# A change to a kernel

A Trainium2 kernel in Tile for eight cores. Each change is traced through the code before it is run; then its result is given, and at the end why.

## The inputs

From the reference program:

~~~python
kernel_name = 'mk_xattn_ffn_d1_seqx_r4_8e1ab7'
~~~

The reference program's inputs, by name, type and shape, before any split over the cores:

~~~text
x: bfloat16 [64, 256, 256]
ctx_1024: bfloat16 [64, 120, 256]
L0_xattn_Wq: bfloat16 [256, 256]
L0_xattn_bq: bfloat16 [256]
L0_xattn_Wk: bfloat16 [256, 256]
L0_xattn_bk: bfloat16 [256]
L0_xattn_Wv: bfloat16 [256, 256]
L0_xattn_bv: bfloat16 [256]
L0_xattn_ln_gamma: bfloat16 [256]
L0_xattn_ln_beta: bfloat16 [256]
L0_ffn_gate_w: bfloat16 [16, 256]
L0_ffn_expert_w: bfloat16 [16, 256, 256]
L0_ffn_expert_b: bfloat16 [16, 256]
~~~

## The kernel

This version passes the check below.

~~~python
import numpy as np
import ml_dtypes
import concourse.bass as bass
from concourse import mybir
from concourse.libnrt import PhysicalAddress, get_dma_mask_from_physical, logical_to_physical_core_id
BF = mybir.dt.bfloat16
F16 = mybir.dt.float16
F32 = mybir.dt.float32
I32 = mybir.dt.int32
U16 = mybir.dt.uint16
ACT = mybir.ActivationFunctionType
ALU = mybir.AluOpType
AX = mybir.AxisListType
PE = mybir.EngineType.PE
AE = mybir.EngineType.Activation
NB = 8
D = 256
E = 16
CHUNKS = ((0, 1), (2, 3), (4, 5), (6,), (7,))
CAPS = {1: 80, 2: 128}
SPLITS = {1: ((0, 516),), 2: ((0, 528), (528, 498))}
TMAX = 512
AB, CB = 5, 3
XS = 3 * TMAX
def input_shard_spec():
    s = ("core_a", "core_b", "hbm")
    return {"x": (s, None, None), "ctx_1024": (s, None, None)}
def _consts():
    bf = ml_dtypes.bfloat16
    o = np.arange(128)
    ident = np.eye(128)
    mask = 64.0 * (o[:, None] // 16 == o[None, :] // 16)
    vtri = -1.0 * (o[:, None] >= o[None, :])
    return np.concatenate([ident, mask, vtri], axis=1).astype(bf)
def _consts32():
    o = np.arange(128)
    rep = 1.0 * (o[:, None] % 16 == o[None, :] % 16)
    grp = 1.0 * (o[:, None] // 16 == np.arange(8)[None, :])
    tie = np.tile(np.arange(16) * 2.0**-20, (128, 1))
    return np.concatenate([rep, grp, tie], axis=1).astype(np.float32)
def _consts16():
    o = np.arange(128)
    i16 = np.tile(np.arange(16), (128, 1))
    i64 = np.tile(np.arange(64), (128, 1))
    tok = o[:, None] + 128 * (np.arange(8)[None, :] // 2)
    return np.concatenate([i16, i64, tok], axis=1).astype(np.float16)
HOP = 0.2
JIT = {15: 1.4, 16: 1.6, 28: 2.16, 29: -1.17, 35: -4.35, 42: 2.88, 44: -2.71}
WARM = (0.6, 24, 0.3)
PAR = {'key': 0.01, 'att': -0.278, 'ln': 0.738, 'front': 0.449, 'route': -2.32, 'exp': 0.351, 'comb': 4.77, 'tight': 0, 'cross': 0.07}
class Driver:
    def __init__(self, slots):
        self.free = dict.fromkeys(("PE", "ACT", "DVE", "POOL"), 0.0)
        self.slots = {k: [(0.0, "")] * n for k, n in slots.items()}
        self.ev = {}
        self.streams = []
    def add(self, rank, gen):
        self.streams.append([rank + JIT.get(len(self.streams), 0), gen, None, False])
    def ready(self, req):
        kind = req[0]
        if kind == "wait":
            toks = [self.ev.get(k) for k in req[1]]
            return None if any(t is None for t in toks) else toks
        if kind == "acq":
            have = self.slots[req[1]]
            if len(have) < req[2]:
                return None
            have.sort()
            got, self.slots[req[1]] = have[: req[2]], have[req[2] :]
            return got
        if kind == "rel":
            self.slots[req[1]] += [req[3]] * req[2]
            return [req[3]]
        self.ev[req[1]] = req[2]
        return [req[2]]
    def start(self, req):
        _, eng, cost, deps = req
        t = self.free[eng]
        for d, e in deps:
            t = max(t, d + (HOP if e and e != eng else 0.07))
        return t
    def step(self, st, val):
        try:
            st[2] = st[1].send(val)
            st[3] = True
        except StopIteration:
            st[2] = None
            self.streams.remove(st)
    def run(self):
        for st in list(self.streams):
            self.step(st, None)
        while self.streams:
            moved = True
            while moved:
                moved = False
                for st in sorted(self.streams, key=lambda q: q[0]):
                    while st in self.streams and st[2][0] != "op":
                        got = self.ready(st[2])
                        if got is None:
                            break
                        moved = True
                        self.step(st, got)
            best = None
            for st in self.streams:
                if st[2][0] == "op":
                    t = self.start(st[2])
                    key = (t + PAR['key'] * st[0], st[0])
                    if best is None or key < best[0]:
                        best = (key, t, st)
            if best is None:
                assert not self.streams, [(q[0], q[2]) for q in self.streams]
                break
            _, t, st = best
            _, eng, cost, _ = st[2]
            self.free[eng] = t + cost
            self.step(st, (t + cost, eng))
def op(eng, cost, *deps):
    flat = []
    for d in deps:
        flat += d if isinstance(d, list) else [d]
    return ("op", eng, cost, flat)
def kernel(tc, ins, outs):
    nc = tc.nc
    out = outs[0]
    x, ctx = ins["x"], ins["ctx_1024"]
    groups = [list(range(8))]
    ctab = nc.inline_tensor(_consts(), name="ctab")
    ctab32 = nc.inline_tensor(_consts32(), name="ctab32")
    ctab16 = nc.inline_tensor(_consts16(), name="ctab16")
    with (
        tc.tile_pool(name="land", bufs=1, space=bass.MemoryType.DRAM) as dp,
        tc.sbuf_pool(name="w", bufs=1) as wp,
        tc.sbuf_pool(name="a", bufs=AB) as ap,
        tc.sbuf_pool(name="c", bufs=CB) as cp,
        tc.sbuf_pool(name="b", bufs=3) as bp,
        tc.psum_pool(name="ptr", bufs=2) as ptr,
        tc.psum_pool(name="pg", bufs=6) as pg,
    ):
        idt = wp.tile([128, 128], BF, name="idt")
        cst = wp.tile([128, 256], BF, name="cst")
        ident = idt[:]
        mask = cst[:, 0:128]
        vtri = cst[:, 128:256]
        cmt = wp.tile([128, 2, 256], BF, name="cmt")
        cmat = cmt[:]
        onest = wp.tile([128, 128], BF, name="onest")
        ones = onest[:]
        e0t = wp.tile([128, 128], BF, name="e0t")
        e0 = e0t[:]
        junkw = wp.tile([128, 256], BF, name="junkw")
        nc.vector.memset(junkw[:], 0.0)
        cst32 = wp.tile([128, 128 + 8 + 16], F32, name="cst32")
        cst16 = wp.tile([128, 16 + 64 + 8], F16, name="cst16")
        rep16 = cst32[:, 0:128]
        grp8 = cst32[:, 128:136]
        tie = cst32[:, 136:152]
        i16 = cst16[:, 0:16]
        i64 = cst16[:, 16:80]
        tok = cst16[:, 80:88]
        eps = wp.tile([128, 1], F32, name="eps")
        nc.vector.memset(eps[:], 1e-5)
        zer = wp.tile([128, E * 8], BF, name="zer")
        nc.vector.memset(zer[:], 0.0)
        nc.vector.memset(e0t[:], 0.0)
        nc.vector.memset(e0t[0:1, :], 1.0)
        nc.vector.memset(onest[:], 1.0)
        nc.vector.memset(cmt[:], -1.0 / 256)
        xin = wp.tile([128, NB, 2, D], BF, name="xin")
        cin = wp.tile([120, 2, D], BF, name="cin")
        cT = wp.tile([128, 2, NB * 120], BF, name="cT")
        wkvT = wp.tile([128, 2, 512], BF, name="wkvT")
        wT = wp.tile([128, 2, E * D], BF, name="wT")
        wq = wp.tile([128, 2, D], BF, name="wq")
        wk = wp.tile([128, 2, D], BF, name="wk")
        wv = wp.tile([128, 2, D], BF, name="wv")
        bq = wp.tile([128, 2], BF, name="bq")
        bkv = wp.tile([128, 512], BF, name="bkv")
        nc.vector.memset(bkv[:], 0.0)
        gam = wp.tile([128, D], BF, name="gam")
        bet = wp.tile([128, D], BF, name="bet")
        gw = wp.tile([E, D], BF, name="gw")
        brow = wp.tile([128, E * D], BF, name="brow")
        crows = ctx.rearrange("b t d -> (b t) d")
        erows = ins["L0_ffn_expert_w"].rearrange("e d h -> (e d) h")
        def xload(lo, hi):
            nc.sync.dma_start(out=xin[:, lo:hi], in_=x[lo:hi].rearrange("b (p j) d -> p b j d", j=2))
        nc.sync.dma_start(out=idt[:], in_=ctab[:, 0:128])
        nc.scalar.dma_start(out=wk[:], in_=ins["L0_xattn_Wk"].rearrange("(c p) i -> p c i", p=128))
        nc.sync.dma_start(out=cin[:], in_=ctx[0:2].rearrange("b t d -> t b d"))
        nc.scalar.dma_start(out=wv[:], in_=ins["L0_xattn_Wv"].rearrange("(c p) i -> p c i", p=128))
        nc.scalar.preload_act_table_set("natural_log_exp_and_others")
        xload(0, 1)
        nc.sync.dma_start(out=wq[:], in_=ins["L0_xattn_Wq"].rearrange("(c p) i -> p c i", p=128))
        nc.sync.dma_start(out=cst[:], in_=ctab[:, 128:])
        xload(1, 2)
        nc.gpsimd.dma_start(out=bkv[0:1, 0:256], in_=ins["L0_xattn_bk"].rearrange("(o d) -> o d", o=1))
        nc.gpsimd.dma_start(out=bkv[0:1, 256:512], in_=ins["L0_xattn_bv"].rearrange("(o d) -> o d", o=1))
        nc.gpsimd.dma_start(out=bq[:], in_=ins["L0_xattn_bq"].rearrange("(c p) -> p c", p=128))
        nc.gpsimd.dma_start(out=bet[:], in_=ins["L0_xattn_ln_beta"][:].partition_broadcast(128))
        nc.gpsimd.dma_start(out=gam[:], in_=ins["L0_xattn_ln_gamma"][:].partition_broadcast(128))
        xload(2, 4)
        nc.gpsimd.dma_start(out=gw[:], in_=ins["L0_ffn_gate_w"][:, :])
        nc.gpsimd.dma_start(out=cst32[:], in_=ctab32[:, :])
        nc.gpsimd.dma_start(out=cst16[:], in_=ctab16[:, :])
        for k in range(2):
            nc.sync.dma_start_transpose(out=cT[:, k, 240:960], in_=crows[240:960, k * 128 : (k + 1) * 128])
        xload(4, 8)
        for q in range(4):
            for k in range(2):
                nc.sync.dma_start_transpose(
                    out=wT[:, k, q * 1024 : (q + 1) * 1024], in_=erows[q * 1024 : (q + 1) * 1024, k * 128 : (k + 1) * 128]
                )
        arr = {k: (t, "DMA") for k, t in dict(id=2.3, cin=2.9, wk=2.5, wv=3.3, x0=3.6, cst=4.3, wq=4.1, bkv=4.3, bq=4.4).items()}
        arr.update({k: (t, "DMA") for k, t in dict(x1=4.7, bet=5.0, gam=5.2, x2=6.0, gw=6.0, c32=6.5, c16=7.0, ctx=8.5, x4=9.5, wT=19.0).items()})
        xarr = ["x0", "x1", "x2", "x2"] + ["x4"] * 4
        gwT = wp.tile([128, 2, E], BF, name="gwT")
        wqs = wp.tile([128, 2, D], BF, name="wqs")
        xss, yts, scs, idxds = [], [], [], {}
        for i in range(CB):
            t = wp.tile([128, 1 + E * 8], F32, name=f"sc{i}")
            nc.vector.memset(t[:, 0:1], 0.0)
            scs.append(t)
            t = wp.tile([128, XS], F32, name=f"xs{i}")
            nc.gpsimd.memset(t[:, 2 * TMAX :], 0.0)
            xss.append(t)
            t = wp.tile([128, XS], F32, name=f"yt{i}")
            yts.append(t)
            for nb, n in ((1, 33), (2, 65)):
                t = wp.tile([128, 2, n], U16, name=f"ix{i}{nb}")
                nc.gpsimd.memset(t[:], 0)
                idxds[i, nb] = t
        def prep_kv():
            for i, (t, n) in enumerate(((wk, "wk"), (wv, "wv"))):
                s = yield ("acq", "tr", 1)
                z = yield op("PE", 0.45, s, arr["id"], arr[n])
                pt = ptr.tile([128, 2, 256], BF, name="tr")
                for k in range(2):
                    for c in range(2):
                        nc.tensor.transpose(pt[:, k, c * 128 : (c + 1) * 128], t[:, c, k * 128 : (k + 1) * 128], ident)
                z = yield op("DVE", 0.34, z)
                nc.vector.tensor_copy(wkvT[:, :, i * 256 : (i + 1) * 256], pt[:])
                yield ("rel", "tr", 1, z)
            yield ("set", ("wkv", 0), z)
        def prep_q():
            z = yield op("DVE", 1.2, arr["wq"], arr["bq"])
            st = wp.tile([128, 2], F32, name="wqst")
            nc.vector.reduce_sum(st[:], wq[:], axis=AX.X)
            nc.vector.tensor_tensor(st[:], bq[:], st[:], op=ALU.subtract)
            nc.vector.tensor_scalar(st[:], st[:], 1.0 / 256, None, op0=ALU.mult)
            for c in range(2):
                nc.vector.tensor_scalar(wqs[:, c], wq[:, c], st[:, c : c + 1], 1.0 / 256, op0=ALU.add, op1=ALU.mult)
            yield ("set", ("wqs", 0), z)
        def prep_c():
            z = yield op("DVE", 0.3, arr["id"])
            for c in range(2):
                v = cmt[:, c, c * 128 : (c + 1) * 128]
                nc.vector.tensor_tensor(v, v, ident, op=ALU.add)
            yield ("set", ("cmat", 0), z)
        def warm():
            t = (0.6, "DVE")
            sl = yield ("acq", "g", 1)
            junk = pg.tile([128, 256], F32, name="g")
            while t[0] < WARM[1]:
                t = yield op("PE", 0.107, (max(t[0], WARM[0]), ""), sl)
                nc.tensor.matmul(junk[:], lhsT=e0, rhs=junkw[:], start=True, stop=True)
            yield ("rel", "g", 1, t)
        def prep_b():
            z = yield op("POOL", 1.9)
            nc.gpsimd.memset(brow[:].bitcast(F32), 0.0)
            nc.sync.dma_start(out=brow[0:1, :], in_=ins["L0_ffn_expert_b"].rearrange("(o e) d -> o (e d)", o=1))
        def prep_g():
            s = yield ("acq", "tr", 1)
            z = yield op("PE", 0.2, s, arr["gw"])
            pt = ptr.tile([128, 2, E], BF, name="tr")
            for k in range(2):
                nc.tensor.transpose(pt[:, k, :], gw[:, k * 128 : (k + 1) * 128], ident[0:16, 0:16])
            z = yield op("DVE", 0.1, z)
            nc.vector.tensor_copy(gwT[:], pt[:])
            yield ("rel", "tr", 1, z)
            yield ("set", ("gwT", 0), z)
        res = wp.tile([128, NB, 2, D], BF, name="res")
        every = dp.tile([7, NB, 256, D], BF, name="every", addr_space="Local")
        x1 = res
        redo_sems = [(tc.alloc_semaphore(f"full{c}"), tc.alloc_semaphore(f"done{c}")) for c in range(len(CHUNKS))]
        drv = Driver({"g": 6, "tr": 2})
        ams, lns, hts, lgs, rts, ygs = {}, {}, {}, {}, {}, {}
        def attmat(b):
            if b >= AB:
                yield ("wait", [("front", b - AB)])
            if b < 2:
                s = yield ("acq", "tr", 1)
                t = yield op("PE", 0.2, s, arr["id"], arr["cin"])
                pt = ptr.tile([128, 2, 120], BF, name="tr")
                for k in range(2):
                    nc.tensor.transpose(pt[:, k, :], cin[:, b, k * 128 : (k + 1) * 128], ident[0:120, 0:120])
                t = yield op("ACT", 0.25, t)
                nc.scalar.copy(cT[:, :, b * 120 : (b + 1) * 120], pt[:])
                yield ("rel", "tr", 1, t)
            w = yield ("wait", [("wkv", 0)])
            s = yield ("acq", "g", 1)
            t = yield op("PE", 0.72, s, w, t if b < 2 else arr["ctx"], arr["bkv"])
            kvp = pg.tile([120, 512], F32, name="g")
            for k in range(2):
                nc.tensor.matmul(kvp[:], lhsT=cT[:, k, b * 120 : (b + 1) * 120], rhs=wkvT[:, k, :], start=(k == 0), stop=False)
            nc.tensor.matmul(kvp[:], lhsT=e0[:, 0:120], rhs=bkv[:], start=False, stop=True)
            t = yield op("ACT", 0.48, t)
            kv = bp.tile([120, 512], BF, name="kvs")
            nc.scalar.copy(kv[:], kvp[:])
            yield ("rel", "g", 1, t)
            s = yield ("acq", "g", 1)
            t = yield op("PE", 0.15, s, t)
            bdp = pg.tile([128, 2, 130], F32, name="g")
            bd = bp.tile([128, 2, 128], BF, name="bd")
            rs = ap.tile([128, 2], F32, name="rs")
            rb = ap.tile([128, 2], BF, name="rb")
            for c in range(2):
                nc.tensor.matmul(
                    bdp[:, c, 0:128],
                    lhsT=kv[:, c * 128 : (c + 1) * 128],
                    rhs=kv[:, 256 + c * 128 : 384 + c * 128],
                    start=True,
                    stop=True,
                )
            t = yield op("DVE", 0.48, t)
            for c in range(2):
                nc.vector.scalar_tensor_tensor(
                    bd[:, c], bdp[:, c, 0:128], 1.0, mask, op0=ALU.mult, op1=ALU.mult, accum_out=rs[:, c : c + 1]
                )
            nc.vector.tensor_scalar(rb[:], rs[:], -1.0 / 256, None, op0=ALU.mult)
            w = yield ("wait", [("wqs", 0)])
            t1 = yield op("PE", 0.12, t, w)
            for i in range(2):
                for c in range(2):
                    nc.tensor.matmul(
                        bdp[:, i, 128:129], lhsT=wqs[:, c, i * 128 : (i + 1) * 128], rhs=rb[:, c : c + 1], start=(c == 0), stop=(c == 1)
                    )
            t1 = yield op("DVE", 0.07, t1)
            nm = ap.tile([128, 2], F32, name="nm")
            nc.vector.tensor_copy(nm[:], bdp[:, :, 128])
            yield ("rel", "g", 1, t1)
            s = yield ("acq", "g", 1)
            t = yield op("PE", 0.65, s, t)
            amp = pg.tile([128, 2, D], F32, name="g")
            assert ("cmat", 0) in drv.ev
            for i in range(2):
                nc.tensor.matmul(amp[:, i], lhsT=ident, rhs=cmat[:, i], start=True, stop=False)
                for c in range(2):
                    nc.tensor.matmul(
                        amp[:, i, c * 128 : (c + 1) * 128],
                        lhsT=wqs[:, c, i * 128 : (i + 1) * 128],
                        rhs=bd[:, c],
                        start=False,
                        stop=(c == 1),
                    )
            t = yield op("ACT", 0.36, t, t1)
            am = ap.tile([128, 2, 2, D], BF, name="ams")
            nc.scalar.activation(am[:, 0, 0], amp[:, 0], ACT.Identity, bias=nm[:, 0:1])
            t = yield op("ACT", 0.36, t)
            nc.scalar.activation(am[:, 1, 0], amp[:, 1], ACT.Identity, bias=nm[:, 1:2])
            yield ("rel", "g", 1, t)
            gb = gam[:].unsqueeze(1).to_broadcast([128, 2, D])
            if b < 2:
                t = yield op("DVE", 0.34, t)
                nc.vector.tensor_tensor(am[:, :, 1], am[:, :, 0], gb, op=ALU.mult)
            else:
                t = yield op("POOL", 1.15, t)
                nc.gpsimd.tensor_tensor(am[:, :, 1], am[:, :, 0], gb, op=ALU.mult)
            ams[b] = am
            yield ("set", ("att", b), t)
        def ln1(b):
            if b >= AB:
                yield ("wait", [("front", b - AB)])
            mv = ap.tile([128, 2, 2], F32, name="mv")
            for j in range(2):
                t = yield op("DVE", 0.42, arr[xarr[b]])
                bs = bp.tile([128, 6], F32, name="bs")
                nc.vector.bn_stats(bs[:], xin[:, b, j])
                nc.vector.bn_aggr(mv[:, j], bs[:])
            t = yield op("ACT", 0.28, t)
            rstd = ap.tile([128, 2], F32, name="rstd")
            nc.scalar.activation(rstd[:], mv[:, :, 1], ACT.Ln, bias=eps[:])
            nc.scalar.activation(rstd[:], rstd[:], ACT.Exp, scale=-0.5)
            xh = bp.tile([128, 2, D], BF, name="xh")
            for j in range(2):
                t = yield op("DVE", 0.26, t)
                nc.vector.tensor_scalar(
                    xh[:, j], xin[:, b, j], mv[:, j, 0:1], rstd[:, j : j + 1], op0=ALU.subtract, op1=ALU.mult
                )
            s = yield ("acq", "tr", 1)
            t = yield op("PE", 0.28, t, s)
            pt = ptr.tile([128, 2, 256], BF, name="tr")
            for j in range(2):
                for k in range(2):
                    nc.tensor.transpose(pt[:, k, j * 128 : (j + 1) * 128], xh[:, j, k * 128 : (k + 1) * 128], ident)
            t = yield op("DVE", 0.34, t)
            xhT = ap.tile([128, 2, 256], BF, name="xhT")
            nc.vector.tensor_scalar(xhT[:], pt[:], 1.0, None, op0=ALU.add)
            yield ("rel", "tr", 1, t)
            t1 = yield op("POOL", 1.15, arr[xarr[b]], arr["bet"])
            xb = ap.tile([128, 2, D], BF, name="xb")
            nc.gpsimd.tensor_tensor(xb[:], xin[:, b], bet[:].unsqueeze(1).to_broadcast([128, 2, D]), op=ALU.add)
            lns[b] = (xhT, xb)
            yield ("set", ("ln1", b), t)
            yield ("set", ("xb", b), t1)
        def front(b):
            c, half = [(i, q.index(b)) for i, q in enumerate(CHUNKS) if b in q][0]
            nt = 2 * len(CHUNKS[c])
            w = [("att", b), ("ln1", b), ("xb", b)]
            if b:
                w.append(("s", b - 1))
            if half == 0 and c >= CB:
                w.append(("gath", c - CB))
                w.append(("wgt", c - CB))
            ta, tl, tx = (yield ("wait", w))[:3]
            if half == 0:
                hts[c] = cp.tile([128, TMAX], F32, name="hT")
                lgs[c] = cp.tile([128, 4, E], F32, name="lg")
            hTt, lg = hts[c], lgs[c]
            am, (xhT, xb) = ams[b], lns[b]
            ssq = ap.tile([128, 2, 2], F32, name="ssq")
            sps = []
            sl = yield ("acq", "g", 2)
            ts = []
            for j in range(2):
                t = yield op("PE", 0.55, ta, tl, sl)
                sp = pg.tile([128, 2, D], F32, name="g")
                for k in range(2):
                    nc.tensor.matmul(
                        sp[:].rearrange("p a d -> p (a d)"),
                        lhsT=xhT[:, k, j * 128 : (j + 1) * 128],
                        rhs=am[:, k].rearrange("p a d -> p (a d)"),
                        start=(k == 0),
                        stop=(k == 1),
                    )
                sps.append(sp)
                ts.append(t)
            yield ("set", ("s", b), t)
            for j in range(2):
                t = yield op("ACT", 0.36, ts[j])
                sq = bp.tile([128, D], BF, name="sq")
                nc.scalar.activation(sq[:], sps[j][:, 0], ACT.Square, accum_out=ssq[:, 0, j : j + 1])
            t = yield op("ACT", 0.4, t)
            rst2 = ap.tile([128, 2], F32, name="rst2")
            nc.scalar.activation(rst2[:], ssq[:, 0], ACT.Ln, bias=eps[:], scale=1.0 / 256)
            nc.scalar.activation(rst2[:], rst2[:], ACT.Exp, scale=-0.5)
            sm = ap.tile([128, 2], F32, name="sm")
            t0 = t
            for j in range(2):
                t = yield op("DVE", 0.4, t0, tx)
                nc.vector.scalar_tensor_tensor(
                    x1[:, b, j], sps[j][:, 1], rst2[:, j : j + 1], xb[:, j], op0=ALU.mult, op1=ALU.add, accum_out=sm[:, j : j + 1]
                )
                ts[j] = t
            yield ("rel", "g", 2, t)
            for j in range(2):
                t = yield op("ACT", 0.4, ts[j])
                sq = bp.tile([128, D], BF, name="sq")
                nc.scalar.activation(sq[:], x1[:, b, j], ACT.Square, accum_out=ssq[:, 1, j : j + 1])
            yield op("DVE", 0.15, ts[1])
            mean = ap.tile([128, 2], F32, name="mean")
            nc.vector.tensor_scalar(mean[:], sm[:], 1.0 / 256, None, op0=ALU.mult)
            m2 = ap.tile([128, 2], F32, name="m2")
            nc.vector.tensor_tensor(m2[:], mean[:], sm[:], op=ALU.mult)
            t = yield op("DVE", 0.07, t)
            nc.vector.tensor_tensor(m2[:], ssq[:, 1], m2[:], op=ALU.subtract)
            t = yield op("ACT", 0.4, t)
            rst3 = ap.tile([128, 2], F32, name="rst3")
            nc.scalar.activation(rst3[:], m2[:], ACT.Ln, bias=eps[:], scale=1.0 / 256)
            nc.scalar.activation(rst3[:], rst3[:], ACT.Exp, scale=-0.5)
            h = bp.tile([128, 2, D], BF, name="h")
            for j in range(2):
                t = yield op("DVE", 0.26, t)
                nc.vector.tensor_scalar(h[:, j], x1[:, b, j], mean[:, j : j + 1], rst3[:, j : j + 1], op0=ALU.subtract, op1=ALU.mult)
            sl = yield ("acq", "tr", 1)
            t = yield op("PE", 0.28, t, sl)
            pt = ptr.tile([128, 2, 256], BF, name="tr")
            for j in range(2):
                for k in range(2):
                    nc.tensor.transpose(pt[:, k, j * 128 : (j + 1) * 128], h[:, j, k * 128 : (k + 1) * 128], ident)
            hv = hTt[:].bitcast(BF).rearrange("p (t k) -> p k t", k=2)[:, :, half * 256 : half * 256 + 256]
            t = yield op("ACT", 0.48, t)
            nc.scalar.copy(hv, pt[:])
            yield ("rel", "tr", 1, t)
            sl = yield ("acq", "g", 1)
            w = yield ("wait", [("gwT", 0)])
            t = yield op("PE", 0.15, t, sl, w, arr["c32"])
            lp = pg.tile([128, 2, E], F32, name="g")
            for j in range(2):
                for k in range(2):
                    nc.tensor.matmul(lp[:, j], lhsT=hv[:, k, j * 128 : (j + 1) * 128], rhs=gwT[:, k], start=(k == 0), stop=(k == 1))
            t = yield op("DVE", 0.1, t)
            nc.vector.tensor_tensor(lg[:, 2 * half : 2 * half + 2], lp[:], tie.unsqueeze(1).to_broadcast([128, 2, E]), op=ALU.subtract)
            yield ("rel", "g", 1, t)
            yield ("set", ("front", b), t)
        def route(c):
            par = c % CB
            nb = len(CHUNKS[c])
            NT, TC, T = 2 * nb, 4 * nb, 256 * nb
            NH = 2 * T // 16
            w = [("front", CHUNKS[c][-1])]
            if c >= CB:
                w += [("exp", c - CB), ("comb", c - CB)]
            t = (yield ("wait", w))[0]
            lg, hTt = lgs[c][:, 0:NT], hts[c][:, 0:T]
            t = yield op("DVE", 0.13, t)
            m = cp.tile([128, NT, 2], F32, name=f"m{nb}")
            nc.vector.reduce_max(m[:, :, 0], lg, axis=AX.X)
            t = yield op("DVE", 0.14, t)
            oh = cp.tile([128, E, NT, 2], BF, name=f"oh{nb}")
            ohv = oh[:].rearrange("p e t c -> p t c e")
            nc.vector.tensor_tensor(ohv[:, :, 0], lg, m[:, :, 0:1].to_broadcast([128, NT, E]), op=ALU.is_equal)
            t = yield op("DVE", 0.14, t)
            l2 = cp.tile([128, NT, E], F32, name=f"l2{nb}")
            nc.vector.scalar_tensor_tensor(l2[:], ohv[:, :, 0], -1e30, lg, op0=ALU.mult, op1=ALU.add)
            t = yield op("DVE", 0.13, t)
            nc.vector.reduce_max(m[:, :, 1], l2[:], axis=AX.X)
            t = yield op("DVE", 0.14, t)
            nc.vector.tensor_tensor(ohv[:, :, 1], l2[:], m[:, :, 1:2].to_broadcast([128, NT, E]), op=ALU.is_equal)
            ohf = oh[:].rearrange("p e t c -> p (e t c)")
            sl = yield ("acq", "g", 1)
            tm = t
            t = yield op("PE", 0.15, t, sl)
            ct = pg.tile([128, 2, E * TC], F32, name="g")
            nc.tensor.matmul(ct[:, 0], lhsT=vtri, rhs=ohf, start=True, stop=True)
            nc.tensor.matmul(ct[:, 1], lhsT=ones, rhs=ohf, start=True, stop=True)
            tw = yield op("DVE", 0.2, tm)
            dl = cp.tile([128, NT, E], F32, name=f"dl{nb}")
            nc.vector.tensor_tensor(dl[:], lg, m[:, :, 0:1].to_broadcast([128, NT, E]), op=ALU.subtract)
            d2 = cp.tile([128, NT], F32, name=f"d2{nb}")
            nc.vector.tensor_tensor(d2[:], m[:, :, 1], m[:, :, 0], op=ALU.subtract)
            sc = scs[par]
            t = yield op("DVE", 0.33, t)
            nc.vector.tensor_tensor_scan(sc[:, 1 : 1 + E * TC], ct[:, 1], zer[:, 0 : E * TC], 0.0, op0=ALU.add, op1=ALU.add)
            sti = cp.tile([1, E + 1], I32, name=f"sti{nb}")
            startv = sc[:, 0 : E * TC].rearrange("p (e q) -> p e q", e=E)[:, :, 0]
            t = yield op("DVE", 0.2, t)
            sel = cp.tile([128, E, TC], F32, name=f"sel{nb}")
            selv = sel[:].rearrange("p e q -> p (e q)")
            nc.vector.tensor_tensor(selv, sc[:, 1 : 1 + E * TC], ct[:, 0], op=ALU.add)
            yield ("rel", "g", 1, t)
            tst = yield op("DVE", 0.27, t)
            nc.vector.tensor_copy(sti[:, 0:E], startv[0:1])
            cnt = cp.tile([1, E], F32, name=f"cnt{nb}")
            endv = sc[:, 1 : 1 + E * TC].rearrange("p (e q) -> p e q", e=E)[:, :, TC - 1]
            nc.vector.tensor_tensor(cnt[:], endv[0:1], startv[0:1], op=ALU.subtract)
            nc.vector.reduce_max(sti[:, E : E + 1], cnt[:], axis=AX.X)
            t = yield op("DVE", 0.2, t)
            nc.vector.tensor_tensor(selv, selv, ohf, op=ALU.mult)
            yield op("ACT", 0.25, tw)
            nc.scalar.activation(dl[:], dl[:], ACT.Exp)
            nc.scalar.activation(d2[:], d2[:], ACT.Exp)
            t = yield op("DVE", 0.2, t)
            pos = cp.tile([128, TC], F32, name=f"pos{nb}")
            nc.vector.reduce_sum(pos[:], sel[:].rearrange("p e q -> p q e"), axis=AX.X)
            t = yield op("DVE", 0.24, t)
            pi = cp.tile([128, 3, TC], I32, name=f"pi{nb}")
            nc.vector.tensor_copy(pi[:, 0], pos[:])
            nc.vector.tensor_scalar(pi[:, 1], pi[:, 0], 15, None, op0=ALU.bitwise_and)
            nc.vector.tensor_scalar(pi[:, 2], pi[:, 0], 4, None, op0=ALU.logical_shift_right)
            t = yield op("DVE", 0.2, t)
            ohl = cp.tile([128, TC, 16], F16, name=f"ohl{nb}")
            nc.vector.tensor_tensor(
                ohl[:], i16.unsqueeze(1).to_broadcast([128, TC, 16]), pi[:, 1].unsqueeze(2).to_broadcast([128, TC, 16]), op=ALU.is_equal
            )
            t = yield op("DVE", 0.3 * nb, t)
            ohh = cp.tile([128, TC, NH], F16, name=f"ohh{nb}")
            nc.vector.tensor_tensor(
                ohh[:], i64[:, 0:NH].unsqueeze(1).to_broadcast([128, TC, NH]), pi[:, 2].unsqueeze(2).to_broadcast([128, TC, NH]), op=ALU.is_equal
            )
            t = yield op("DVE", 0.2, t)
            nc.vector.tensor_tensor(ohl[:], ohl[:], tok[:, 0:TC].unsqueeze(2).to_broadcast([128, TC, 16]), op=ALU.mult)
            sl = yield ("acq", "g", 1)
            t = yield op("PE", 0.35, t, sl)
            il = pg.tile([16, NH], F32, name="g")
            for q in range(TC):
                nc.tensor.matmul(il[:], lhsT=ohl[:, q], rhs=ohh[:, q], start=(q == 0), stop=(q == TC - 1))
            t1 = yield op("DVE", 0.14, t)
            prhs = cp.tile([128, 2, NT, 8], F32, name=f"prhs{nb}")
            nc.vector.tensor_tensor(
                prhs[:].rearrange("p c t g -> p t c g"),
                pos[:].rearrange("p (t c) -> p t c", c=2).unsqueeze(3).to_broadcast([128, NT, 2, 8]),
                grp8.unsqueeze(1).unsqueeze(1).to_broadcast([128, NT, 2, 8]),
                op=ALU.mult,
            )
            t = yield op("ACT", 0.1, t)
            ils = cp.tile([16, NH], F32, name=f"ils{nb}")
            nc.scalar.copy(ils[:], il[:])
            yield ("rel", "g", 1, t)
            sl = yield ("acq", "g", 1)
            t = yield op("PE", 0.3, t, sl)
            ip = pg.tile([128, 2, NH], F32, name="g")
            nc.tensor.matmul(ip[:, 0], lhsT=rep16[0:16, :], rhs=ils[:], start=True, stop=True)
            t1 = yield op("PE", 0.3, t, t1)
            nc.tensor.matmul(ip[:, 1], lhsT=rep16, rhs=prhs[:].rearrange("p c t g -> p (c t g)"), start=True, stop=True)
            t = yield op("DVE", 0.2, t1)
            nc.vector.tensor_copy(idxds[par, nb][:, :, 0:NH], ip[:])
            yield ("rel", "g", 1, t)
            yield ("set", ("route", c), tst)
            for lo, n in SPLITS[nb]:
                t = yield op("POOL", 0.11 + 0.36 * nb, t)
                gath(xss[par], hTt, idxds[par, nb][:, 0], lo, n)
            yield ("set", ("gath", c), t)
            tw = yield op("DVE", 0.4, t)
            wgt = cp.tile([128, 2, NT], F32, name=f"wgt{nb}")
            nc.vector.reduce_sum(wgt[:, 0], dl[:], axis=AX.X)
            nc.vector.reciprocal(wgt[:, 0], wgt[:, 0])
            nc.vector.tensor_tensor(wgt[:, 1], wgt[:, 0], d2[:], op=ALU.mult)
            rts[c] = (sti, wgt)
            yield ("set", ("wgt", c), tw)
        def gath(dst, table, idx, lo, n):
            nc.gpsimd.indirect_copy(dst[:, lo : lo + n], table, idx[:, lo // 16 : (lo + n + 15) // 16], i_know_this_is_slow=True)
        def load_starts(sti):
            vals = []
            for r in range(2):
                _, v = nc.values_load_multi_w_load_instructions(
                    sti[0:1, r * 8 + 1 : r * 8 + 9],
                    engines=[PE, AE],
                    min_val=0,
                    max_val=2 * TMAX,
                    skip_runtime_bounds_check_because="prefix sums of one-hot rows",
                )
                vals += list(v)
            return [0] + vals
        def redo(c, nb, most, xv, yv, sti):
            CAP, T = CAPS[nb], 256 * nb
            yp = pg.tile([128, 512], F32, name="g")
            full, done = redo_sems[c]
            with tc.If(most > CAP):
                with tc.tile_critical(name=f"redo{c}", sync_engine=PE):
                    with nc.Fori(0, E, engines=[PE, AE]) as e:
                        v = nc.values_load(
                            sti[0:1, bass.ds(e, 1)],
                            engines=[PE, AE],
                            min_val=0,
                            max_val=2 * TMAX,
                            skip_runtime_bounds_check_because="prefix sums of one-hot rows",
                        )
                        for m in range(2):
                            nc.tensor.wait_ge(done, e * 2 + m)
                            nc.tensor.matmul(
                                yp[:, 0:T],
                                lhsT=brow[:, bass.ds(e * D + m * 128, 128)],
                                rhs=e0[:, 0:1].to_broadcast([128, T]),
                                start=True,
                                stop=False,
                            )
                            for k in range(2):
                                mm = nc.tensor.matmul(
                                    yp[:, 0:T],
                                    lhsT=wT[:, k, bass.ds(e * D + m * 128, 128)],
                                    rhs=xv[:, k, bass.ds(v, T)],
                                    start=False,
                                    stop=(k == 1),
                                )
                            mm.then_inc(full, 1)
                            nc.scalar.wait_ge(full, e * 2 + (m + 1))
                            nc.scalar.activation(yv[:, m, bass.ds(v, T)], yp[:, 0:T], ACT.Relu).then_inc(done, 1)
        def experts(c):
            par = c % CB
            nb = len(CHUNKS[c])
            CAP, T = CAPS[nb], 256 * nb
            ts, tg, _ = yield ("wait", [("route", c), ("gath", c), ("wgt", c)])
            sti = rts[c][0]
            tp = yield op("PE", 1.0, ts)
            ta = yield op("ACT", 0.8, ts)
            row0 = load_starts(sti)
            most = row0[E]
            xs, yt = xss[par], yts[par]
            xv = xs[:].bitcast(BF).rearrange("p (s k) -> p k s", k=2)
            yv = yt[:].bitcast(BF).rearrange("p (s m) -> p m s", m=2)
            for e2 in range(0, E, 2):
                sl = yield ("acq", "g", 1)
                yp = pg.tile([128, 2, 2, CAP], F32, name="g")
                tt = []
                for a in range(2):
                    t = yield op("PE", 0.03 + 0.0031 * CAP, tg, sl, arr["wT"])
                    e = e2 + a
                    for m in range(2):
                        w0 = e * D + m * 128
                        nc.tensor.matmul(yp[:, a, m], lhsT=brow[:, w0 : w0 + 128], rhs=e0[:, 0:CAP], start=True, stop=False)
                        for k in range(2):
                            nc.tensor.matmul(
                                yp[:, a, m],
                                lhsT=wT[:, k, w0 : w0 + 128],
                                rhs=xv[:, k, bass.ds(row0[e], CAP)],
                                start=False,
                                stop=(k == 1),
                            )
                    tt.append(t)
                for a in range(2):
                    t = yield op("ACT", 0.12 + CAP / 600, tt[1])
                    nc.scalar.activation(yv[:, :, bass.ds(row0[e2 + a], CAP)], yp[:, a], ACT.Relu)
                yield ("rel", "g", 1, t)
            sl = yield ("acq", "g", 1)
            t = yield op("PE", 0.4, t, sl)
            t = yield op("ACT", 0.4, t)
            redo(c, nb, most, xv, yv, sti)
            yield ("rel", "g", 1, t)
            yg = cp.tile([128, 2 * TMAX + 4], F32, name="yg")
            ygs[c] = yg
            tl = []
            for lo, n in SPLITS[nb]:
                t = yield op("POOL", 0.14 + 0.7 * nb, t)
                gath(yg, yt[:, 0 : 2 * T], idxds[par, nb][:, 1], lo, n)
                tl.append(t)
            yield ("set", ("exp", c), t)
            yield ("set", ("yg", c), tl[0])
        def combine(c, send):
            tg, _, tw = yield ("wait", [("exp", c), ("yg", c), ("wgt", c)])
            yg, wgt = ygs[c], rts[c][1]
            NT, T = 2 * len(CHUNKS[c]), 256 * len(CHUNKS[c])
            gv = yg[:, 0 : 2 * T].bitcast(BF).rearrange("p (c t s m) -> p c t m s", c=2, t=NT, m=2)
            for t in range(NT):
                b, j = CHUNKS[c][t // 2], t % 2
                sl = yield ("acq", "g", 1)
                q0 = yield op("PE", 0.28, tg, sl)
                pt = pg.tile([128, 2, D], F32, name="g")
                for q in range(2):
                    for m in range(2):
                        nc.tensor.matmul(pt[:, q, m * 128 : (m + 1) * 128], lhsT=gv[:, q, t, m], rhs=ident, start=True, stop=True)
                q1 = yield op("DVE", 0.4, q0, tw)
                r = bp.tile([128, D], BF, name="r")
                nc.vector.scalar_tensor_tensor(r[:], pt[:, 0], wgt[:, 0, t : t + 1], x1[:, b, j], op0=ALU.mult, op1=ALU.add)
                q1 = yield op("DVE", 0.4, q1)
                nc.vector.scalar_tensor_tensor(res[:, b, j], pt[:, 1], wgt[:, 1, t : t + 1], r[:], op0=ALU.mult, op1=ALU.add)
                yield ("rel", "g", 1, q1)
            yield op("POOL", 0.1, q1)
            send(c)
            yield ("set", ("comb", c), q1)
        with tc.collective(replica_groups=groups, shared_outs=[every[:]], sems=len(CHUNKS)) as cc:
            def route_to_root(arm, rank):
                base = arm.logical - arm.logical % 8
                phys = [logical_to_physical_core_id(base + r, arm.node_id_4, trn_type="TRN2") for r in (0, rank)]
                return PhysicalAddress.from_phys(phys[0], node_id=arm.node_id_4), get_dma_mask_from_physical(phys[1], phys[0])
            def send(g):
                lo, hi = CHUNKS[g][0], CHUNKS[g][-1] + 1
                for arm in tc.SwitchCoreId([mybir.EngineType.Pool, mybir.EngineType.SP], n=256):
                    rank = arm.logical % 8
                    if rank:
                        pa, mask = route_to_root(arm, rank)
                        cc.remote_dma(
                            every[rank - 1, lo:hi].rearrange("b (p j) d -> p b (j d)", j=2),
                            res[:, lo:hi].rearrange("p b j d -> p b (j d)"),
                            remote_sem=cc.sems[g],
                            pid=pa.pnc,
                            routing_id=pa.rid,
                            dma_engine_mask=mask,
                        )
                    else:
                        if g == 0:
                            cc.wait_entry_barrier(synchronizes=[every[:]])
                        total = sum(bin(route_to_root(arm, r)[1]).count("1") for r in range(1, 8))
                        cc.wait_inc(cc.sems[g], total, acquire=[every[:, lo:hi]])
                        nc.sync.dma_start(out=out[lo:hi].rearrange("b (p j) d -> p b j d", j=2), in_=res[:, lo:hi])
                        ov = out.rearrange("(r b) t d -> r b (t d)", r=8)
                        nc.sync.dma_start(out=ov[1:8, lo:hi], in_=every[:, lo:hi].rearrange("r b t d -> r b (t d)"))
            drv.add(-2, prep_kv())
            drv.add(-1, prep_q())
            drv.add(-3, prep_c())
            drv.add(2, prep_g())
            drv.add(80, prep_b())
            drv.add(WARM[2] / PAR["key"], warm())
            for b in range(NB):
                drv.add(b + PAR['att'], attmat(b))
                drv.add(b + PAR['ln'], ln1(b))
                drv.add(b + PAR['front'], front(b))
            for c in range(len(CHUNKS)):
                last = CHUNKS[c][-1]
                drv.add(last + PAR['route'], route(c))
                drv.add(last + PAR['exp'], experts(c))
                drv.add(last + PAR['comb'], combine(c, send))
            with tc.manual_schedule(engines={PE, AE, mybir.EngineType.DVE, mybir.EngineType.Pool}):
                drv.run()
            print("model", drv.free)
~~~

## The check

Each version is built for the chip and then run in the instruction-level simulator with its race detector on. The run must end, and the outputs must be finite and agree with the reference within bounds. A version can fail by a data race, a semaphore race, a deadlock, NaN or inf, wrong values, a read of memory that it has not written, or a refusal by the build. The simulator fills memory that was never written with NaN and refuses most reads of bytes that still belong to an earlier tile. Tile gives a tile its slot at its first write; tiles of one tag take their slots in the order in which the code first writes them, while other ready work may be reordered; a deadlock over slots is found when the kernel is built. The race detector takes semaphore waits and drains, with what follows from them, as order. Queue order serves between TensorE's matmuls and transposes, except in the row-tile case below; on another engine it does not order a compute instruction's write after an earlier compute instruction's read, whatever the distance. It also counts as data races, when nothing orders them, two engines on one PSUM bank and 32-partition quadrant, reads included; two matmuls from different row tiles of one tiling mode into one bank and quadrant; and two Pool instructions in which different Q7 cores both read or both write the same 16 partitions, the cores being counted from each operand's start partition. A wait on an engine's compute instruction covers its earlier compute instructions. Most reads of SBUF or PSUM bytes last written under another tensor's name are refused, padding included.

## Change 1, to the kernel above

~~~diff
--- before.py
+++ after.py
@@ -41,13 +41,13 @@
 def _consts16():
     o = np.arange(128)
     i16 = np.tile(np.arange(16), (128, 1))
-    i64 = np.tile(np.arange(64), (128, 1))
+    i64 = np.tile(16 * np.arange(64), (128, 1))
     tok = o[:, None] + 128 * (np.arange(8)[None, :] // 2)
     return np.concatenate([i16, i64, tok], axis=1).astype(np.float16)
 HOP = 0.2
-JIT = {15: 1.4, 16: 1.6, 28: 2.16, 29: -1.17, 35: -4.35, 42: 2.88, 44: -2.71}
+JIT = {}
 WARM = (0.6, 24, 0.3)
-PAR = {'key': 0.01, 'att': -0.278, 'ln': 0.738, 'front': 0.449, 'route': -2.32, 'exp': 0.351, 'comb': 4.77, 'tight': 0, 'cross': 0.07}
+PAR = {'key': 0.01, 'att': -0.278, 'ln': 0.738, 'front': 0.449, 'route': -2.32, 'exp': 0.351, 'comb': 2.77, 'tight': 0, 'cross': 0.07}
 class Driver:
     def __init__(self, slots):
         self.free = dict.fromkeys(("PE", "ACT", "DVE", "POOL"), 0.0)
@@ -204,7 +204,8 @@
         nc.gpsimd.dma_start(out=cst16[:], in_=ctab16[:, :])
         for k in range(2):
             nc.sync.dma_start_transpose(out=cT[:, k, 240:960], in_=crows[240:960, k * 128 : (k + 1) * 128])
-        xload(4, 8)
+        xload(4, 7)
+        nc.sync.dma_start(out=xin[:, 7], in_=x[7].rearrange("(j p) d -> p j d", j=2))
         for q in range(4):
             for k in range(2):
                 nc.sync.dma_start_transpose(
@@ -497,10 +498,10 @@
             nb = len(CHUNKS[c])
             NT, TC, T = 2 * nb, 4 * nb, 256 * nb
             NH = 2 * T // 16
-            w = [("front", CHUNKS[c][-1])]
+            w = [("front", b) for b in reversed(CHUNKS[c])]
             if c >= CB:
                 w += [("exp", c - CB), ("comb", c - CB)]
-            t = (yield ("wait", w))[0]
+            t = max((yield ("wait", w))[: len(CHUNKS[c])])
             lg, hTt = lgs[c][:, 0:NT], hts[c][:, 0:T]
             t = yield op("DVE", 0.13, t)
             m = cp.tile([128, NT, 2], F32, name=f"m{nb}")
@@ -553,19 +554,21 @@
             pos = cp.tile([128, TC], F32, name=f"pos{nb}")
             nc.vector.reduce_sum(pos[:], sel[:].rearrange("p e q -> p q e"), axis=AX.X)
             t = yield op("DVE", 0.24, t)
-            pi = cp.tile([128, 3, TC], I32, name=f"pi{nb}")
-            nc.vector.tensor_copy(pi[:, 0], pos[:])
-            nc.vector.tensor_scalar(pi[:, 1], pi[:, 0], 15, None, op0=ALU.bitwise_and)
-            nc.vector.tensor_scalar(pi[:, 2], pi[:, 0], 4, None, op0=ALU.logical_shift_right)
+            pi = cp.tile([128, TC], I32, name=f"pi{nb}")
+            ph = cp.tile([128, 2, TC], F16, name=f"ph{nb}")
+            nc.vector.tensor_copy(pi[:], pos[:])
+            nc.vector.tensor_scalar(pi[:], pi[:], 15, None, op0=ALU.bitwise_and)
+            nc.vector.tensor_copy(ph[:, 0], pi[:])
+            nc.vector.tensor_tensor(ph[:, 1], pos[:], pi[:], op=ALU.subtract)
             t = yield op("DVE", 0.2, t)
             ohl = cp.tile([128, TC, 16], F16, name=f"ohl{nb}")
             nc.vector.tensor_tensor(
-                ohl[:], i16.unsqueeze(1).to_broadcast([128, TC, 16]), pi[:, 1].unsqueeze(2).to_broadcast([128, TC, 16]), op=ALU.is_equal
+                ohl[:], i16.unsqueeze(1).to_broadcast([128, TC, 16]), ph[:, 0].unsqueeze(2).to_broadcast([128, TC, 16]), op=ALU.is_equal
             )
             t = yield op("DVE", 0.3 * nb, t)
             ohh = cp.tile([128, TC, NH], F16, name=f"ohh{nb}")
             nc.vector.tensor_tensor(
-                ohh[:], i64[:, 0:NH].unsqueeze(1).to_broadcast([128, TC, NH]), pi[:, 2].unsqueeze(2).to_broadcast([128, TC, NH]), op=ALU.is_equal
+                ohh[:], i64[:, 0:NH].unsqueeze(1).to_broadcast([128, TC, NH]), ph[:, 1].unsqueeze(2).to_broadcast([128, TC, NH]), op=ALU.is_equal
             )
             t = yield op("DVE", 0.2, t)
             nc.vector.tensor_tensor(ohl[:], ohl[:], tok[:, 0:TC].unsqueeze(2).to_broadcast([128, TC, 16]), op=ALU.mult)
@@ -661,8 +664,9 @@
             CAP, T = CAPS[nb], 256 * nb
             ts, tg, _ = yield ("wait", [("route", c), ("gath", c), ("wgt", c)])
             sti = rts[c][0]
-            tp = yield op("PE", 1.0, ts)
-            ta = yield op("ACT", 0.8, ts)
+            ts = (ts[0] + 0.6, ts[1])
+            yield op("PE", 0.75, ts)
+            yield op("ACT", 0.85, ts)
             row0 = load_starts(sti)
             most = row0[E]
             xs, yt = xss[par], yts[par]
@@ -673,7 +677,7 @@
                 yp = pg.tile([128, 2, 2, CAP], F32, name="g")
                 tt = []
                 for a in range(2):
-                    t = yield op("PE", 0.03 + 0.0031 * CAP, tg, sl, arr["wT"])
+                    t = yield op("PE", 0.0031 * CAP + 0.005, tg, sl, arr["wT"])
                     e = e2 + a
                     for m in range(2):
                         w0 = e * D + m * 128
@@ -692,8 +696,8 @@
                     nc.scalar.activation(yv[:, :, bass.ds(row0[e2 + a], CAP)], yp[:, a], ACT.Relu)
                 yield ("rel", "g", 1, t)
             sl = yield ("acq", "g", 1)
-            t = yield op("PE", 0.4, t, sl)
-            t = yield op("ACT", 0.4, t)
+            t = yield op("PE", 0.7, t, sl)
+            t = yield op("ACT", 0.3, t)
             redo(c, nb, most, xv, yv, sti)
             yield ("rel", "g", 1, t)
             yg = cp.tile([128, 2 * TMAX + 4], F32, name="yg")
@@ -724,24 +728,34 @@
                 q1 = yield op("DVE", 0.4, q1)
                 nc.vector.scalar_tensor_tensor(res[:, b, j], pt[:, 1], wgt[:, 1, t : t + 1], r[:], op0=ALU.mult, op1=ALU.add)
                 yield ("rel", "g", 1, q1)
-            yield op("POOL", 0.1, q1)
-            send(c)
+                if c == len(CHUNKS) - 1:
+                    yield op("POOL", 0.1, q1)
+                    send(c, t)
+            if c < len(CHUNKS) - 1:
+                yield op("POOL", 0.1, q1)
+                send(c)
             yield ("set", ("comb", c), q1)
-        with tc.collective(replica_groups=groups, shared_outs=[every[:]], sems=len(CHUNKS)) as cc:
+        with tc.collective(replica_groups=groups, shared_outs=[every[:]], sems=len(CHUNKS) + 1) as cc:
             def route_to_root(arm, rank):
                 base = arm.logical - arm.logical % 8
                 phys = [logical_to_physical_core_id(base + r, arm.node_id_4, trn_type="TRN2") for r in (0, rank)]
                 return PhysicalAddress.from_phys(phys[0], node_id=arm.node_id_4), get_dma_mask_from_physical(phys[1], phys[0])
-            def send(g):
+            def views(t, lo, hi, half):
+                if half is None:
+                    return t[lo:hi].rearrange("b (p j) d -> p b (j d)", j=2)
+                return t[lo, half * 128 : half * 128 + 128]
+            def send(g, half=None):
                 lo, hi = CHUNKS[g][0], CHUNKS[g][-1] + 1
+                sem = cc.sems[g + (half or 0)]
+                mine = res[:, lo:hi].rearrange("p b j d -> p b (j d)") if half is None else res[:, lo, half]
                 for arm in tc.SwitchCoreId([mybir.EngineType.Pool, mybir.EngineType.SP], n=256):
                     rank = arm.logical % 8
                     if rank:
                         pa, mask = route_to_root(arm, rank)
                         cc.remote_dma(
-                            every[rank - 1, lo:hi].rearrange("b (p j) d -> p b (j d)", j=2),
-                            res[:, lo:hi].rearrange("p b j d -> p b (j d)"),
-                            remote_sem=cc.sems[g],
+                            views(every[rank - 1], lo, hi, half),
+                            mine,
+                            remote_sem=sem,
                             pid=pa.pnc,
                             routing_id=pa.rid,
                             dma_engine_mask=mask,
@@ -750,10 +764,17 @@
                         if g == 0:
                             cc.wait_entry_barrier(synchronizes=[every[:]])
                         total = sum(bin(route_to_root(arm, r)[1]).count("1") for r in range(1, 8))
-                        cc.wait_inc(cc.sems[g], total, acquire=[every[:, lo:hi]])
-                        nc.sync.dma_start(out=out[lo:hi].rearrange("b (p j) d -> p b j d", j=2), in_=res[:, lo:hi])
-                        ov = out.rearrange("(r b) t d -> r b (t d)", r=8)
-                        nc.sync.dma_start(out=ov[1:8, lo:hi], in_=every[:, lo:hi].rearrange("r b t d -> r b (t d)"))
+                        ov = out.rearrange("(r b) t d -> r b t d", r=8)
+                        if half is None:
+                            land, dst = every[:, lo:hi], ov[1:8, lo:hi]
+                            land_f, dst_f = (v.rearrange("r b t d -> r b (t d)") for v in (land, dst))
+                        else:
+                            rows = slice(half * 128, half * 128 + 128)
+                            land, dst = every[:, lo, rows], ov[1:8, lo, rows]
+                            land_f, dst_f = (v.rearrange("r t d -> r (t d)") for v in (land, dst))
+                        cc.wait_inc(sem, total, acquire=[land])
+                        nc.sync.dma_start(out=views(out, lo, hi, half), in_=mine)
+                        nc.sync.dma_start(out=dst_f, in_=land_f)
             drv.add(-2, prep_kv())
             drv.add(-1, prep_q())
             drv.add(-3, prep_c())
~~~

### Trace

1. The hunks, in diff order.
 - `_consts16`: `i64` now holds 0, 16, ..., 1008 in fp16.
 - `JIT` is emptied and `comb` goes from 4.77 to 2.77; both only reorder the `Driver` streams.
 - `xload(4, 8)` becomes `xload(4, 7)` plus a DMA into `xin[:, 7]` with rows as `(j p)`.
 - `route`: waits on all fronts of a chunk; `pi` shrinks to `[128, TC]` I32, and a new tag `ph{nb}` `[128, 2, TC]` F16 feeds the two one-hot compares.
 - `experts`: model costs, and `ts` shifted by 0.6.
 - `combine`: chunk 4 sends once per half.
 - collective: 6 semaphores, `views`, `send(g, half)`, new root views.

2. Constants and index split. For chunk 0, `TC` = 8 and `NH` = 32·nb = 64; for chunk 4, `TC` = 4 and `NH` = 32. A position 777 gives `pi` = 777 & 15 = 9, `ph[:, 0]` = 9.0, `ph[:, 1]` = 768.0; `i64[48]` = 768, so column 48 matches, as 777 >> 4 did before. The first position 0 matches column 0; the last, 1023, gives 15 and 1008, column 63. Multiples of 16 up to 1008 are exact in fp16. Does each element get a whole number? `pos` sums integer counts below 2^24, exact in the VectorE fp32 arithmetic that the Trainium skill's VectorE page states. The one-hots are unchanged.

3. Operands of that block. `nc.vector.tensor_scalar(pi[:], pi[:], 15, None, op0=ALU.bitwise_and)` is in place over identical addresses, I32 to I32. `tensor_tensor(ph[:, 1], pos[:], pi[:], op=ALU.subtract)` mixes F32 and I32 into F16; VectorE converts streams to fp32, and all three are `[128, TC]` SBUF operands starting at partition 0. `ph[:, 0]` and `ph[:, 1]` are both written before `ohl` and `ohh` read them. Is `ohl` still multiplied by `tok` only after its compare? That line is untouched. Space: `pi2` falls from 96 to 32 bytes per buffer and `ph2` takes 32, so there is no growth.

4. `route`'s wait. `w` starts with the reversed fronts, 2 for chunks 0 to 2 and 1 for 3 and 4; the `exp` and `comb` entries follow. The slice takes exactly the fronts. Tokens are `(time, engine)` tuples, so `max` works. In `experts`, `ts = (ts[0] + 0.6, ts[1])` is still a tuple that `op` accepts. The dropped names `tp` and `ta` have no printed reader.

5. Batch 7's layout. `xin[p, 7, j]` now holds token `j*128 + p`. `ln1`, `front` and the experts work per token, and `tok` counts columns `128*t + p` of `hT`, not rows of `x`. So only the output mapping matters. `res[:, 7, half]` goes to `t[7, half*128 : half*128+128]`, row `half*128 + p`: the same token. On ranks 1 to 7 the target is `every[rank - 1]`, and the root copies `every[:, 7, rows]` to `ov[1:8, 7, rows]`, `[7, 128, 256]` on both sides, then `[7, 32768]`. Batches 4 to 6 keep `(p j)` in both `xload` and `views` with `half is None`. Are all bytes of `xin[:, 7]` written? `x[7]` is 256 rows, 2 × 128: yes.

6. The sends. Chunk 4 has `NT` = 2. Trip t=0 writes `res[:, 7, 0]`, then `send(4, 0)`; t=1 writes `res[:, 7, 1]`, then `send(4, 1)`. Does the second write touch what the first DMA still reads? No: `j` differs, 512 bytes per partition each, disjoint. Is `t` still the loop integer at `send(c, t)`? In that body only `q0`, `q1`, `r`, `pt`, `sl`, `b`, `j` are assigned. The tail `if c < len(CHUNKS) - 1` sends chunks 0 to 3 once.

7. Semaphores. `cc.sems[g + (half or 0)]`: chunks 0 to 3 use 0 to 3, halves use 4 and 5; `sems=len(CHUNKS) + 1` is 6, so index 5 exists. Each has one DMA per sender, and the root waits for `total`, the mask bits over ranks 1 to 7, calculated as before. Could a half-1 increment satisfy the half-0 wait? They are different semaphores. Each `wait_inc` acquires `land`, exactly the bytes that the following DMA reads. The root's `views(out, ...)` goes to batches 0 to 7 of `out` and `dst_f` to `ov[1:8]`: disjoint.

8. Entry barrier. `if g == 0: cc.wait_entry_barrier` comes with chunk 0's send. `comb` is at 3.77 for chunk 0 and 5.77, 7.77, 8.77, 9.77 for the rest; `experts(0)` has the earliest route and the lowest rank. `combine(1)` would need `exp` 1 well ahead of `exp` 0, which the start-time picking does not favour. `wait_inc` at the root depends only on other cores' sends, and those arms wait for no later root step, so no cycle between cores appears.

9. Schedule order and slots. Does removing `JIT` open a slot deadlock? The Driver's emission is one sequential program, so a cycle needs more live tiles of a tag than buffers. `g` and `tr` are counted by `acq`/`rel`; `front` takes its two together, and no stream asks for a second slot while holding one. `cp`: chunk-3 tiles wait for `gath`, `wgt`, `exp` and `comb` of chunk 0; `ph2` has three uses in three buffers, `ph1` two. `ap`: `attmat` and `ln1` for b ≥ 5 wait on `front` b-5.

10. `bp` has 3 buffers and no gate. `kvs`: batches 2, 3 and 4 become ready together at `ctx` = 8.5, which is three; batch 5 waits on `front(0)`. A fourth live one would need batch 0 or 1, with data by 2.9, still between its ACT copy and its PE reads then. `xh`: x arrives at 3.6, 4.7, 6.0, 6.0, 9.5, and transposes are picked by start time. `h`: four fronts would have to sit between the DVE write and the PE transposes. An expert stream yields its ACT operations between PE pairs, so another stream's PE operation with an earlier start goes in between. No four-deep pile-up follows, though the full model is not run here.

11. Other order effects. `assert ("cmat", 0) in drv.ev`: `prep_c` has rank -3 and starts near 2.5, while `amp` needs `wkv` and `wqs`, both after 4. `prep_b` has key 0.8, so `brow` is written before any expert matmul is emitted. `x1 = res`: `r` reads `x1[:, b, j]` before `res[:, b, j]` is written, in one stream. Two `experts` streams may overlap with 16 loaded values each on PE and ACT; the register limit is not shown, and no exp stream was in the old `JIT`.

12. Weighing. No certain fault appears. The riskiest new access is the half-chunk landing zone `every[:, 7, rows]`, closed by `cc.wait_inc(sem, total, acquire=[land])` on its own semaphore; the layout change is closed by `t[lo, half * 128 : half * 128 + 128]` matching `(j p)`. The residual doubt is a slot deadlock in `bp` or register pressure under the new order. The forecast is a pass.

Verdict before the run: it passes the check (chance of passing: 83 in 100).

### Result

The version passed the check.

## Why change 1 passed

A near version read memory that it had not written, or went out of bounds:

~~~text
concourse.bass_interp.WorkerFailure: Worker process crashed during simulation: 1 (exit code 1), 2 (exit code 1), 3 (exit code 1), 4 (exit code 1), 5 (exit code 1), 6 (exit code 1), 7 (exit code 1), 8 (exit code 1)
Worker 1 raised RuntimeError: Attempt to read data for sbuf tensor lg_775 (id: 178) accessed memory that's partially uninitialized
(The other workers' errors are in this exception's `raised`, and on stderr.)
~~~

From that version to this one (the hunks that bear on the fault; 8 others are left out):

~~~diff
--- before.py
+++ after.py
@@ -42,11 +42,11 @@
     o = np.arange(128)
     i16 = np.tile(np.arange(16), (128, 1))
-    i64 = np.tile(np.arange(64), (128, 1))
+    i64 = np.tile(16 * np.arange(64), (128, 1))
     tok = o[:, None] + 128 * (np.arange(8)[None, :] // 2)
     return np.concatenate([i16, i64, tok], axis=1).astype(np.float16)
 HOP = 0.2
-JIT = {8: -6.0, 10: -0.15, 15: 6.49, 16: 3.84, 20: 6.15, 23: -2.19, 25: 0.9, 29: 3.11, 31: -4.01, 32: 3.93, 33: -0.45, 35: 1.66, 40: 4.04, 47: -1.13}
-WARM = (0.6, 24, 0.1)
-PAR = {'key': 0.016, 'att': -1.858, 'ln': -0.74, 'front': 0.369, 'route': -2.465, 'exp': -3.54, 'comb': -4.903, 'tight': 0, 'cross': 0.07}
+JIT = {}
+WARM = (0.6, 24, 0.3)
+PAR = {'key': 0.01, 'att': -0.278, 'ln': 0.738, 'front': 0.449, 'route': -2.32, 'exp': 0.351, 'comb': 2.77, 'tight': 0, 'cross': 0.07}
 class Driver:
     def __init__(self, slots):
@@ -498,8 +499,8 @@
             NT, TC, T = 2 * nb, 4 * nb, 256 * nb
             NH = 2 * T // 16
-            w = [("front", CHUNKS[c][-1])]
+            w = [("front", b) for b in reversed(CHUNKS[c])]
             if c >= CB:
                 w += [("exp", c - CB), ("comb", c - CB)]
-            t = (yield ("wait", w))[0]
+            t = max((yield ("wait", w))[: len(CHUNKS[c])])
             lg, hTt = lgs[c][:, 0:NT], hts[c][:, 0:T]
             t = yield op("DVE", 0.13, t)
~~~

`route` is where this most easily breaks. It reads `lgs[c][:, 0:NT]` as `lg`, both halves of a two-batch chunk, but each `front(b)` writes only `lg[:, 2 * half : 2 * half + 2]`. Code emission must put both writes before the read; Tile tracks dependencies in the order written. `w = [("front", b) for b in reversed(CHUNKS[c])]` forces that whatever order the `Driver` picks.

The near version has `w = [("front", CHUNKS[c][-1])]` together with another `JIT`. Streams 20 and 23 are `front(4)` and `front(5)`: their ranks become 4 + 0.369 + 6.15 = 10.519 and 5 + 0.369 - 2.19 = 3.179. The only tie between them is `("s", b - 1)`, which orders the score matmuls, not the logits. The message says that a read of `lg_775` met memory that is "partially uninitialized". Only `route` reads `lg`, and its wait covers the last front of the chunk, so the unwritten part is columns 0:2, which the chunk's first front fills: `route` was written before that front's write. The message does not name the chunk; chunk 2 is the only pair whose ranks descend, which points to `front(5)` finishing before `front(4)`.

The passing starting kernel has the same single wait. Its `JIT` moves only one front, stream 29 (`front(7)`, alone in its chunk), so paired fronts kept ascending ranks; its order protected it, not its wait. The rule comes from the message and the check: a version can fail by a read of memory that it has not written.

On a chip. No chip run of this version is shown, and a pass in the simulator leaves that open.

The trace in hindsight. The forecast was right, but the deciding danger was not tested. Of the new wait, step 4 checked only that the slice "takes exactly the fronts" and that `max` works on the tokens; step 9 asked of the emptied `JIT` only whether it "open[s] a slot deadlock". Neither asked whether `route` could be written before the other half of `lg`, and step 12 called the landing zone riskiest.

Step 6 is false in "only `q0`, `q1`, `r`, `pt`, `sl`, `b`, `j` are assigned": the inner loops also assign `q` and `m`; `t` still survives. Step 10's "data by 2.9" is false for the tile `kvs`: its matmul operation also carries `arr["bkv"]`, 4.3.

Steps 8 to 11 rested partly on an unrun schedule model and an unshown register limit; the pass settles the slot and register doubts for this schedule.

To carry over. When a change reorders generator streams that emit code, check for every tile filled in parts by several streams that its reader waits for all of those whose parts it reads, not just the one expected last.
